# A change to a kernel

A Trainium2 kernel in raw Bass. Each change is traced through the code before it is run; then its result is given, and at the end why.

## The inputs

The reference program's inputs, by name, type and shape:

~~~text
x: float32 [2, 2048, 512]
ctx_1024: float32 [2, 77, 512]
mask_Bx1x1xS2_ff1: float32 [2, 1, 1, 77]
L0_xattn_wq: float32 [512, 512]
L0_xattn_bq: float32 [512]
L0_xattn_wk: float32 [512, 512]
L0_xattn_bk: float32 [512]
L0_xattn_wv: float32 [512, 512]
L0_xattn_bv: float32 [512]
L0_xattn_wo: float32 [512, 512]
L0_xattn_bo: float32 [512]
L0_ffn_w_q: float32 [512, 2048]
L0_ffn_bn_gamma: float32 [2048]
L0_ffn_bn_beta: float32 [2048]
L0_ffn_keys: float32 [8, 128, 2, 128]
L0_ffn_down_embed: float32 [16384, 512]
L0_ffn_up_embed: float32 [16384, 512]
~~~

## The kernel

This version passes the check below. Parts that the changes do not touch are left out, as marked.

~~~python
import math
from contextlib import ExitStack
import concourse.bass as bass
from concourse import mybir
F32 = mybir.dt.float32
BF16 = mybir.dt.bfloat16
U32 = mybir.dt.uint32
ALU = mybir.AluOpType
ACT = mybir.ActivationFunctionType
AX = mybir.AxisListType
P = 128
B, S, D = 2, 2048, 512
SK, H = 77, 16
HD = D // H
NT = B * S // P
TPB = S // P
KC = D // P
G = 4
GK = G * SK
PH, NK, TOP = 8, 128, 8
NM = 2 * PH
QD = NM * P
NPICK = PH * TOP
LN_EPS = 1e-5
BN_EPS = 1e-5
QSCALE = float(HD) ** -0.5
NCH = -(-H * SK // P)
CH = 3
FIRST_HEAD = [min(c * P // SK, H - CH) for c in range(NCH)]
VW = CH * HD
CHUNK_GROUPS = [range(c, min(c + 4, NCH)) for c in range(0, NCH, 4)]
NG = len(CHUNK_GROUPS)
SLOTS = 32
HALF = TOP // 2
HALVES = NPICK // HALF
GROUPS = SLOTS // HALF + 1
RING = 4
def xattn_peer(nc, x, x_T, ctxT, mask, wq, bq, wk, bk, wv, bv, v_keep, wo, bo,
# ... lines 39 to 41 left out
    with ExitStack() as persistent:
        def maker(stack, block=""):
            def sb(name, shape, dt=F32):
                return stack.enter_context(nc.sbuf_tensor(block + name, shape, dt))
            def ps(name, shape, dt=F32):
                return stack.enter_context(nc.psum_tensor(block + name, shape, dt))
            def sem(name):
                return stack.enter_context(nc.semaphore(block + name))
            return sb, ps, sem
# ... lines 51 to 86 left out
def attention_block(nc, make, banks, xsum, inv_tokens, x_v, x_T, ctxT, mask, wq, bq, wk, bk, wv, bv,
# ... lines 88 to 95 left out
    def early(parts, tiles, shape):
        first = [next(late) for _ in range(tiles)][0]
        n = math.prod(shape)
        names = " ".join("abc"[:len(shape)])
        return x2_all[0:parts, first * D:first * D + n]\
            .rearrange(f"p ({names}) -> p {names}", **dict(zip("abc", shape)))
# ... lines 102 to 126 left out
    Q_BANK, PROBT_BANK, ATT_BANK, OUT_BANK = 0, 4, 6, 7
    att_ps = banks[:, ATT_BANK, :].rearrange("p (c n) -> p c n", c=KC)
    out_ps = banks[:, OUT_BANK, :]
    V_BANK, K_BANK = 1, 4
    PACK_BANKS = (3, 1, 2, 4)
# ... lines 132 to 145 left out
    ev = {n: sem(n) for n in names}
    def wait(eng, name, count):
        if count > 0:
            eng.wait_ge(ev[name], count)
    def by_row(tile):
        view = tile.rearrange("p (g r) k -> p r g k", r=G)
        return [view[:, r] for r in range(G)]
    def score_bank(first, r):
        return banks[:, first + r, 0:KC * SK].rearrange("p (g k) -> p g k", g=KC)
    with nc.Block() as block:
        @block.sync
        def _(sp):
            def load_x(t):
                wait(sp, "x2_done", t - X_RING + 1)
                sp.dma_start(x_t[:, t % X_RING, :], x_v[t]).then_inc(x_in[t % X_RING], 16)
            def load_xT(t):
                wait(sp, "q_done", t - XT_RING + 1)
                sp.dma_start(xT_t[:, t % XT_RING], x_T[t]).then_inc(xT_in[t % XT_RING], 16)
            def load_chunks(w, slot, arrived):
                for c in range(KC):
                    sp.dma_start(attn_w[:, slot, c, :], w[c * P:(c + 1) * P, :]).then_inc(arrived[c], 16)
            sp.dma_start(ctx_sb[:, :, :], ctxT.rearrange("(c p) n -> p c n", p=P)).then_inc(ctx_in, 16)
            load_chunks(wk, 2, wk_in)
            load_chunks(wv, 3, wv_in)
            load_chunks(wq, 0, wq_in)
            sp.dma_start(keep_sb[:, :, :], v_keep).then_inc(keep_in, 16)
            load_xT(0)
            load_x(0)
            load_xT(1)
            load_x(1)
            sp.dma_start(attn_w[:, 1], wo.rearrange("(c p) n -> p c n", p=P)).then_inc(wo_in, 16)
            load_xT(2)
            load_x(2)
            load_x(3)
            for s in range(NT + 2):
                if s + 4 < NT:
                    load_x(s + 4)
                if s + 3 < NT:
                    load_xT(s + 3)
                if s >= 2:
                    b = s - 2
                    sp.wait_ge(ev["x2_done"], b + 1)
                    wait(sp, "xn2_done", b - X2_OUTS + 1)
                    sp.dma_start(x2_dram[b], x2_all[:, b * D:(b + 1) * D])\
                      .then_inc(x2_out[b % X2_OUTS], 16)
                if s < KC:
                    sp.dma_start(wq2[:, s, :], w_q[s * P:(s + 1) * P, :]).then_inc(w_in, 16)
                    some = slice(s * NM // KC, (s + 1) * NM // KC)
                    sp.dma_start(wq2T[:, some, :],
                                 w_qT.rearrange("(m p) n -> p m n", p=P)[:, some, :])\
                      .then_inc(w_in, 16)
            for i in range(X2_OUTS):
                sp.wait_ge(x2_out[i], 16 * (NT // X2_OUTS))
        @block.gpsimd
        def _(pool):
            def first_rstd(t):
                pool.wait_ge(ev["stats_eps"], t + 1)
                pool.tensor_tensor(rstd[:, t:t + 1], var_eps[:, t:t + 1], minus_half[:, 0:1], ALU.pow)\
                    .then_inc(ev["rstd_done"], 1)
            def add_bo(t):
                if t == 0:
                    pool.wait_ge(bo_in, 16)
                pool.wait_ge(ev["stats_done"], t + 1)
                x = x_t[:, t % X_RING, :]
                pool.tensor_tensor(x, x, bo_b[:, :], ALU.add).then_inc(ev["xr_bias"], 1)
            def second_rstd(b):
                pool.wait_ge(ev["stats2_eps"], b + 1)
                pool.tensor_tensor(rstd2[:, b:b + 1], var_eps2[:, b:b + 1], minus_half[:, 0:1], ALU.pow)\
                    .then_inc(ev["rstd2_done"], 1)
            def norm_x2(b):
                x2 = x2_all[:, b * D:(b + 1) * D]
                pool.wait_ge(ev["rstd2_done"], b + 1)
                pool.wait_ge(x2_out[b % X2_OUTS], (b // X2_OUTS + 1) * 16)
                pool.tensor_scalar(x2, x2, mean_var2[:, b, 0:1], rstd2[:, b:b + 1],
                                   ALU.subtract, ALU.mult).then_inc(ev["xn2_done"], 1)
                pool.wait_ge(ev["xn2_done"], b + 1)
                wait(pool, "xsum_done", b)
                pool.tensor_tensor(xsum, xsum, x2, ALU.add).then_inc(ev["xsum_done"], 1)
            pool.memset(ident[:, :], 0.0).then_inc(ev["ident_zero"], 1)
            pool.memset(minus_half[:, :], -0.5)
            pool.memset(ones[:, :], 1.0)
            pool.memset(centre[:, :], QSCALE / D).then_inc(ev["centre_made"], 1)
            pool.wait_ge(ev["ident_zero"], 1)
            pool.affine_select(out=ident[:, :], in_=ident[:, :], compare_op=ALU.not_equal, fill=1.0,
                               base=0, pattern=[[-1, P]], channel_multiplier=1)\
                .then_inc(ev["ident_made"], 1)
            pool.memset(xsum, 0.0)
            pool.memset(inv_tokens, 1.0 / (NT * P)).then_inc(ev["sums_ready"], 1)
            pool.wait_ge(ev["centre_made"], 1)
            pool.wait_ge(ev["sums_ready"], 1)
            first_rstd(0)
            add_bo(0)
            for s in range(NT + 3):
                if s + 1 < NT:
                    first_rstd(s + 1)
                if 0 <= s - 2 < NT:
                    second_rstd(s - 2)
                if s + 1 < NT:
                    add_bo(s + 1)
                if 0 <= s - 3 < NT:
                    norm_x2(s - 3)
        @block.vector
        def _(dve):
            def first_stats(t):
                dve.wait_ge(x_in[t % X_RING], (t // X_RING + 1) * 16)
                dve.bn_stats(stats[:, t % 2, :], x_t[:, t % X_RING, :]).then_inc(ev["stats_done"], 1)
                dve.wait_ge(ev["stats_done"], t + 1)
                dve.bn_aggr(mean_var[:, t, :], stats[:, t % 2, :]).then_inc(ev["stats_aggr"], 1)
                dve.wait_ge(ev["stats_aggr"], t + 1)
                dve.tensor_scalar(var_eps[:, t:t + 1], mean_var[:, t, 1:2], LN_EPS, None, ALU.add)\
                   .then_inc(ev["stats_eps"], 1)
            def keep_bias(b):
                to = by_row(score_bias[b])
                mb = mask_bias[:, b * SK:(b + 1) * SK].unsqueeze(1).to_broadcast([P, KC, SK])
                dve.wait_ge(ev["bias_done"], b + 1)
                for r in range(G):
                    dve.scalar_tensor_tensor(out=to[r], in0=score_bank(K_BANK, r), scalar=QSCALE, in1=mb,
                                             op0=ALU.mult, op1=ALU.add).then_inc(ev["bias_kept"], 1)
            def mask_scores(t):
# ... lines 265 to 275 left out
                dve.tensor_reduce(neg_max[:, t % 2, :], prob[:, t % 2], AX.X, ALU.max, negate=True)\
                   .then_inc(ev["max_done"], 1)
            def normalize(t, half):
                n = 2 * t + half
                some = slice(half * H // 2, (half + 1) * H // 2)
# ... lines 281 to 289 left out
            def residual(b):
                x2 = x2_all[:, b * D:(b + 1) * D]
                dve.wait_ge(ev["wo_done"], b + 1)
                dve.wait_ge(ev["xr_bias"], b + 1)
                dve.tensor_tensor(x2, out_ps, x_t[:, b % X_RING, :], ALU.add).then_inc(ev["x2_done"], 1)
                dve.wait_ge(ev["x2_done"], b + 1)
                dve.bn_stats(stats2[:, b % 2, :], x2).then_inc(ev["stats2_done"], 1)
# ... lines 297 to 301 left out
            def bias_values(b):
                dve.wait_ge(ev["v_made"], b + 1)
                dve.tensor_tensor(v_sb[:, b, :], banks[0:SK, V_BANK + b, :], bv_b, ALU.add)\
                   .then_inc(ev["v_biased"], 1)
            def pack_values():
                dve.wait_ge(keep_in, 16)
                for i, bank in enumerate(PACK_BANKS):
                    b, part = divmod(i, KC // B)
                    some = slice(part * chunks_a_bank, (part + 1) * chunks_a_bank)
                    dve.wait_ge(ev["packed"], i + 1)
                    dve.tensor_tensor(v_pack[:, b, some, :],
                                      banks[:, bank, 0:chunks_a_bank * VW]
                                      .rearrange("p (c n) -> p c n", n=VW),
                                      keep_sb[:, some, :], ALU.mult).then_inc(ev["pack_kept"], 1)
# ... lines 316 to 356 left out
        def _(act):
            def copy_qT(t):
                act.wait_ge(ev["q_done"], t + 1)
                wait(act, "score_done", t)
                act.activation(qT[:, :, :], banks[:, Q_BANK, :].rearrange("p (c n) -> p c n", c=KC),
                               ACT.Copy).then_inc(ev["qT_done"], 1)
            def exps(t, heads):
                for h in heads:
                    ins = act.activation(prob[:, t % 2, h, :], prob[:, t % 2, h, :], ACT.Exp,
                                         bias=neg_max[:, t % 2, h:h + 1])
                    if h % (H // 2) == H // 2 - 1:
                        ins.then_inc(ev["exp_done"], 1)
            def copy_probT(b, r):
                act.wait_ge(ev["probT_turned"], b * NG + r + 1)
                wait(act, "att_part", (b - 1) * NG + r + 1)
                n = len(CHUNK_GROUPS[r]) * P
                act.activation(probT[:, r, 0:n], banks[:, PROBT_BANK + r % 2, 0:n], ACT.Copy)\
                   .then_inc(ev["probT_done"], 1)
            def copy_attT(b):
                act.wait_ge(ev["att_part"], (b + 1) * NG)
                wait(act, "wo_done", b)
                act.activation(attT[:, :, :], att_ps, ACT.Copy).then_inc(ev["attT_done"], 1)
            act.dma_start(bk_sb[:, :], bk).then_inc(bk_in, 16)
            act.dma_start(bq_sb[:, :], bq).then_inc(bq_in, 16)
            act.dma_start(mask_bias[:, :], mask.partition_broadcast(P)).then_inc(mask_in, 16)
            act.dma_start(bv_b, bv.partition_broadcast(SK)).then_inc(bv_in, 16)
            act.dma_start(bo_b[:, :], bo.partition_broadcast(P)).then_inc(bo_in, 16)
            copy_qT(0)
            for s in range(NT + 1):
                now, back = s < NT, s >= 1
                if back:
                    copy_probT(s - 1, 0)
                    copy_probT(s - 1, 1)
                if now:
                    act.wait_ge(ev["max_done"], s + 1)
                    exps(s, range(0, 8))
                if back:
                    copy_probT(s - 1, 2)
                if now:
                    exps(s, range(8, 12))
                if back:
                    copy_attT(s - 1)
                if now:
                    exps(s, range(12, 14))
                if s + 1 < NT:
                    copy_qT(s + 1)
                if now:
                    exps(s, range(14, 16))
        @block.tensor
        def _(pe):
            def scores_of(first, queries, b):
                for g in range(KC):
                    for r in range(G):
                        rows = slice(r * HD, (r + 1) * HD)
                        mm = pe.matmul(score_bank(first, r)[:, g, :], queries[rows, g, :],
                                       k_sb[rows, g, b * SK:(b + 1) * SK], start=True, stop=True)
                return mm
            def project(t, js):
                for j in js:
                    if j == 0:
                        pe.wait_ge(xT_in[t % XT_RING], (t // XT_RING + 1) * 16)
                        wait(pe, "masked", (t - 1) * G + 1)
                    for c in range(KC):
                        mm = pe.matmul(banks[:, Q_BANK, j * P:(j + 1) * P],
                                       attn_w[:, 0, c, j * P:(j + 1) * P], xT_t[:, t % XT_RING, c, :],
                                       start=(c == 0), stop=(c == KC - 1))
                    if j == KC - 1:
                        mm.then_inc(ev["q_done"], 1)
            def score(t):
                pe.wait_ge(ev["qT_done"], t + 1)
                wait(pe, "masked", t * G)
                scores_of(0, qT, t // TPB).then_inc(ev["score_done"], 1)
            def turn_prob(b, r):
                pe.wait_ge(ev["normed"], 2 * b + (1 if r == 0 else 2))
                wait(pe, "probT_done", b * NG + (r - 1 if r >= 2 else 0))
                for i, c in enumerate(CHUNK_GROUPS[r]):
                    mm = pe.transpose(banks[:, PROBT_BANK + r % 2, i * P:(i + 1) * P],
                                      prob_pad[:, b % 2, c * P:(c + 1) * P], ident[:, :])
                mm.then_inc(ev["probT_turned"], 1)
# ... lines 436 to 449 left out
            def output(b, cs):
                if 0 in cs:
                    pe.wait_ge(ev["attT_done"], b + 1)
                    wait(pe, "x2_done", b)
                for c in cs:
                    mm = pe.matmul(out_ps, attT[:, c, :], attn_w[:, 1, c, :],
                                   start=(c == 0), stop=(c == KC - 1))
                if KC - 1 in cs:
                    mm.then_inc(ev["wo_done"], 1)
# ... lines 459 to 470 left out
            def make_values(b):
                for c in range(KC):
                    pe.wait_ge(wv_in[c], 16)
                    mm = pe.matmul(banks[0:SK, V_BANK + b, :], ctx_sb[:, c, b * SK:(b + 1) * SK],
                                   attn_w[:, 3, c, :], start=(c == 0), stop=(c == KC - 1))
                mm.then_inc(ev["v_made"], 1)
# ... lines 477 to 553 left out
def expert_block(nc, make, banks, table, x2_dram, out_v, keysT, gammaT, betaT, rows, wq2, wq2T, cov,
# ... lines 555 to 558 left out
    NQ = NM // 4
# ... lines 560 to 567 left out
    keys_sb = more_rows[:, :, :].rearrange("p s n -> p (s n)")[:, 0:QD]
    def four(n):
        g = n % GROUPS
        return more_rows if g == GROUPS - 1 else rows[:, g * HALF:(g + 1) * HALF, :]
# ... lines 572 to 575 left out
    diag = sb("diag", [P, RING, HALF, P])
# ... lines 577 to 581 left out
    HP = NPICK // 2
# ... lines 583 to 591 left out
    hid = sb("hid", [P, RING, HALF])
    act_h = sb("act_h", [P, RING, HALF])
# ... lines 594 to 597 left out
    out_ps = banks[:, 4:6, :]
# ... lines 599 to 601 left out
    ident_ps = bias_ps[:, 0:P]
    row_in = [sem(f"row_in{i}") for i in range(GROUPS)]
    x2_in = [sem(f"x2_in{i}") for i in range(2)]
    y_out = [sem(f"y_out{i}") for i in range(2)]
    keys_in = sem("keys_in")
    issued = sem("issued")
    ev = {n: sem(n) for n in """xn_done turned xnT_done scored seeded topped early_done shifted
        exp_done idx_done multiplied summed ident_kept gelu_done coef_done diag_done up_done y_done consts yw_done var_done
        mean_done var_eps rs_done scale_made offset_made offset_done raw_done normed scaled bias_done
        bias_kept a_done amat_done flagged offset_wide cov_kept act_kept mu_kept
        squared""".split()}
    def wait(eng, name, count):
        if not isinstance(count, int) or count > 0:
            eng.wait_ge(ev[name], count)
    def ring(t, par, half):
        return (half % 2) * 2 + par
    def run(step):
        for t in range(NT):
            step(t, t % 2, t // 2, min(3, NT - 1 - t), t == 0)
    with nc.Block() as block:
        @block.sync
        def _(sp):
            sp.dma_start(gamma[:, :], gammaT).then_inc(keys_in, 16)
            sp.dma_start(beta[:, :], betaT).then_inc(keys_in, 16)
            sp.dma_start(keys_sb[:, :], keysT).then_inc(keys_in, 16)
            def load(t, par, half):
                sp.dma_start(x2_t[:, bass.ts(ring(t, par, half), D)], x2_dram[t])\
                  .then_inc(x2_in[par], 16)
            def store(t, par, half):
                wait(sp, "y_done", t + 1)
                sp.dma_start(out_v[t], x2_t[:, bass.ts(ring(t, par, half), D)])\
                  .then_inc(y_out[par], 16)
            load(0, 0, 0)
            load(1, 1, 0)
            sp.wait_ge(x2_in[0], 16)
            load(2, 0, 1)
            sp.wait_ge(x2_in[1], 16)
            load(3, 1, 1)
            store(0, 0, 0)
            with sp.Fori(0, NT // 2 - 2) as half:
                for par in range(2):
                    t = half * 2 + par
                    if par == 0:
                        store_t, store_half = t + 1, half
                    else:
                        store_t, store_half = t + 1, half + 1
                    sp.wait_ge(y_out[par], (half + 1) * 16)
                    load(t + 4, par, half + 2)
                    store(store_t, 1 - par, store_half)
            for t in range(NT - 3, NT):
                store(t, t % 2, t // 2)
            for par in range(2):
                sp.wait_ge(y_out[par], 16 * (NT // 2))
        @block.gpsimd
        def _(pool):
            pool.iota(iota_u[:, :], pattern=[[1, TOP]], base=0, channel_multiplier=0)\
                .then_inc(ev["consts"], 1)
            for q in range(NM // 4):
                some = slice(4 * q, 4 * q + 4)
                wait(pool, "var_eps", q + 1)
                pool.tensor_tensor(rs[:, some], var[:, some], minus_half[:, some], ALU.pow)\
                    .then_inc(ev["rs_done"], 1)
            for n in range(NT * HALVES):
                t, j = divmod(n, HALVES)
                if j % (HALVES // 2) == 0:
                    wait(pool, "idx_done", t * 2 + j // (HALVES // 2) + 1)
                if n >= GROUPS:
                    wait(pool, "up_done", n + 1 - GROUPS)
                if n == 6:
                    wait(pool, "amat_done", NM)
                pool.sem_inc(issued, 1)
                for k in range(HALF):
                    at = j * HALF + k
                    pool.indirect_dma_start(
                        four(n)[:, k, :], None, table[:, :],
                        bass.IndirectOffsetOnAxis(ap=idx[:, t % 2, at:at + 1], axis=0))\
                        .then_inc(row_in[n % GROUPS], 16)
        @block.vector
        def _(dve):
# ... lines 681 to 693 left out
            def norm_queries(q):
                wait(dve, "raw_done", q + 1)
                wait(dve, "scored", q - 1)
                wait(dve, "offset_done", q + 1)
                for i in range(4):
                    m = 4 * q + i
                    at = slice((q % 2 * 4 + i) * P, (q % 2 * 4 + i + 1) * P)
                    dve.tensor_scalar(q_norm[:, at], q_ps[:, q % 2, i * P:(i + 1) * P],
                                      scale[:, m:m + 1], offset[:, m:m + 1], ALU.mult, ALU.add)\
                       .then_inc(ev["normed"], 1)
            def keep_moments(j):
                own, beside = slice(j * P, (j + 1) * P), slice((j + 1) * P, D)
                dve.tensor_scalar(cov[:, j, own], banks[:, j, own], 1.0 / (NT * P), None, ALU.mult)
                dve.tensor_scalar(cov[:, j, beside], banks[:, j, beside], 2.0 / (NT * P), None, ALU.mult)\
                   .then_inc(ev["cov_kept"], 1)
            def query_moments():
# ... lines 710 to 713 left out
                for m in range(NM):
# ... lines 715 to 734 left out
                    if m % 4 == 1 and m > 4:
                        fold(m // 4 - 1)
            def normed_into(out, t, par, half):
                return dve.tensor_scalar(
                    out, x2_t[:, bass.ts(ring(t, par, half), D)],
                    mean_var2[:, bass.ds(t, 1), 0:1].rearrange("p a b -> p (a b)"),
                    rstd2[:, bass.ds(t, 1)], ALU.subtract, ALU.mult)
            def norm(t, par, half):
                dve.wait_ge(x2_in[par], (half + 1) * 16)
                wait(dve, "turned", t)
                normed_into(xn[:, :], t, par, half).then_inc(ev["xn_done"], 1)
            def norm_again(t, par, half):
                return normed_into(xn_ps[:, par, :], t, par, half)
            HH = PH // 2
            def top_values(q):
                for i in range(4):
                    m = 4 * q + i
                    ins = dve.max(top_s[:, m * TOP:(m + 1) * TOP],
                                  score_ps[:, q % 2, i * NK:(i + 1) * NK])
                return ins
            def top_places(q):
                for i in range(4):
                    m = 4 * q + i
                    h = m // 2
                    ins = dve.max_index(top_i[:, h // HH, m % 2, h % HH, :],
                                        top_s[:, m * TOP:(m + 1) * TOP],
                                        score_ps[:, q % 2, i * NK:(i + 1) * NK])
                return ins
            s4 = top_s[:, :].rearrange("p (h a k) -> p a h k", a=2, h=PH)
            flat_sums = sums[:, :, :, :].rearrange("p h a b -> p h (a b)")
            def pair_sums(d):
                heads = slice(d * HH, (d + 1) * HH)
                return dve.tensor_tensor(
                    sums[:, :, :, :], s4[:, 0, heads].unsqueeze(3).to_broadcast([P, HH, TOP, TOP]),
                    s4[:, 1, heads].unsqueeze(2).to_broadcast([P, HH, TOP, TOP]), ALU.add)
            def pair_best(d):
                for i in range(HH):
                    ins = dve.max(best[:, d * HH + i, :], flat_sums[:, i, :])
                return ins
            def pair_places(d):
                for i in range(HH):
                    h = d * HH + i
                    ins = dve.max_index(best_i[:, h * TOP:(h + 1) * TOP], best[:, h, :],
                                        flat_sums[:, i, :])
                return ins
            def shift_best():
                return dve.tensor_tensor(expo[:, :, :], best[:, :, :],
                                         best[:, :, 0:1].to_broadcast([P, PH, TOP]), ALU.subtract)
            def exp_sum():
                return dve.tensor_reduce(esum[:, :], expo[:, :, :], AX.X, ALU.add)
            def exp_inverse():
                return dve.reciprocal(esum[:, :], esum[:, :])
            def weights(par):
                return dve.tensor_tensor(prob[:, par, :].rearrange("p (h k) -> p h k", h=PH),
                                         expo[:, :, :],
                                         esum[:, :].unsqueeze(2).to_broadcast([P, PH, TOP]), ALU.mult)
            flat_places = where_i[:, :, :].rearrange("p a n -> p (a n)")
            flat_onehot = onehot[:, :, :, :].rearrange("p a n j -> p (a n) j")
            onehot4 = onehot[:, :, :, :].rearrange("p a (h k) j -> p (a h) k j", k=TOP)
            def split_places(d):
                half_picks = slice(d * HP, (d + 1) * HP)
                dve.tensor_scalar(where_i[:, 0, :], best_i[:, half_picks], 3, None,
                                  ALU.logical_shift_right)
                return dve.tensor_scalar(where_i[:, 1, :], best_i[:, half_picks], TOP - 1, None,
                                         ALU.bitwise_and)
            def mark_places():
                return dve.tensor_tensor(flat_onehot,
                                         flat_places.unsqueeze(2).to_broadcast([P, 2 * HP, TOP]),
                                         iota_f[:, :].unsqueeze(1).to_broadcast([P, 2 * HP, TOP]),
                                         ALU.is_equal)
            def keep_marked(d):
                places = top_i[:, d].rearrange("p a h j -> p (a h) j")
                return dve.tensor_tensor(onehot4, onehot4,
                                         places.unsqueeze(2).to_broadcast([P, PH, TOP, TOP]), ALU.mult)
            def pick_marked():
                return dve.tensor_reduce(picked[:, :, :].rearrange("p a n -> p (a n)"), flat_onehot,
                                         AX.X, ALU.add)
            def indices(par, d):
                return dve.scalar_tensor_tensor(out=idx[:, par, d * HP:(d + 1) * HP],
                                                in0=picked[:, 0, :], scalar=float(NK),
                                                in1=picked[:, 1, :], op0=ALU.mult, op1=ALU.add)\
                   .then_inc(ev["idx_done"], 1)
            def products(t, par, j):
                down = four(t * HALVES + j)[:, :, 0:D]
                return dve.tensor_tensor(
                    down, down, xn_ps[:, par, :].unsqueeze(1).to_broadcast([P, HALF, D]), ALU.mult)
            def coefficients(t, par, j):
                wait(dve, "gelu_done", t * HALVES + j + 1)
                dve.tensor_tensor(coef[:, j % RING, :], act_h[:, j % RING, :],
                                  prob[:, par, j * HALF:(j + 1) * HALF], ALU.mult)\
                   .then_inc(ev["coef_done"], 1)
            def diagonals(t, j):
                wait(dve, "coef_done", t * HALVES + j + 1)
                wait(dve, "up_done", t * HALVES + j + 1 - RING)
                dve.tensor_tensor(diag[:, j % RING, :, :],
                                  ident_ps.unsqueeze(1).to_broadcast([P, HALF, P]),
                                  coef[:, j % RING, :].unsqueeze(2).to_broadcast([P, HALF, P]),
                                  ALU.mult).then_inc(ev["diag_done"], 1)
            def finish(t, par, half):
                wait(dve, "up_done", (t + 1) * HALVES)
                x2 = x2_t[:, bass.ts(ring(t, par, half), D)]
                dve.tensor_tensor(x2, out_ps[:, par, :], x2, ALU.add).then_inc(ev["y_done"], 1)
            def step(t, par, half, more, first):
                for j in range(HALVES):
                    n = t * HALVES + j
                    dve.wait_ge(row_in[n % GROUPS], (n // GROUPS + 1) * 64)
                    made_products = products(t, par, j)
                    if first and j == 0:
                        made_products.then_inc(ev["multiplied"], 1)
                    if j in (4, 6, 11, 14) and more >= 2:
                        wait(dve, "scored", (t + 2) * NQ + (4, 6, 11, 14).index(j) + 1)
                    if j > 0:
                        coefficients(t, par, j - 1)
                    elif not first:
                        coefficients(t - 1, 1 - par, HALVES - 1)
                    if j == 0:
                        if more >= 1:
                            top_places(3)
                    if j == 1:
                        if more >= 1:
                            split_places(0)
                        if not first:
                            indices(par, 1)
                    if j == 2 and more >= 1:
                        pair_sums(1)
                    if j == 3 and more >= 1:
                        mark_places()
                    if j == 4:
                        if more >= 2:
                            top_values(0)
                        if more >= 1:
                            pair_best(1)
                    if j == 5:
                        if more >= 1:
                            keep_marked(0)
                        if not first:
                            finish(t - 1, 1 - par, half + par - 1)
                    if j == 6:
                        if more >= 2:
                            top_values(1)
                        if more >= 1:
                            pair_places(1)
                            shift_best()
                    if j == 7:
                        if more >= 2:
                            top_places(0)
                        if more >= 1:
                            pick_marked()
                    if j == 8 and more >= 1:
                        split_places(1)
                        norm_again(t + 1, 1 - par, half + par)
                    if j == 9:
                        if more >= 2:
                            top_places(1)
                        if more >= 1:
                            indices(1 - par, 0)
                    if j == 10 and more >= 1:
                        mark_places()
                        exp_sum()
                    if j == 11 and more >= 2:
                        top_values(2)
                        pair_sums(0)
                    if j == 12:
                        if more >= 1:
                            keep_marked(1)
                            exp_inverse()
                        if more >= 3:
                            norm(t + 3, 1 - par, half + par + 1)
                    if j == 13 and more >= 2:
                        pair_best(0)
                    if j == 14 and more >= 2:
                        top_values(3)
                        top_places(2)
                    if j == 15:
                        if more >= 1:
                            pick_marked()
                            weights(1 - par)
                        if more >= 2:
                            pair_places(0)
                    if j > 0:
                        diagonals(t, j - 1)
                    elif not first:
                        diagonals(t - 1, HALVES - 1)
            made = 0
            def now(ins):
                nonlocal made
                ins.then_inc(ev["early_done"], 1)
                made += 1
                wait(dve, "early_done", made)
            def top(t, q):
                wait(dve, "scored", t * NQ + q + 1)
                now(top_values(q))
                top_places(q).then_inc(ev["topped"], 1)
            wait(dve, "consts", 1)
            dve.tensor_copy(iota_f[:, :], iota_u[:, :])
            query_moments()
            norm_queries(0)
            fold(NQ - 1)
            for q in range(1, NQ):
                norm_queries(q)
                top(0, q - 1)
            top(0, NQ - 1)
            wait(dve, "topped", NQ)
            for d in range(2):
                now(pair_sums(d))
# ... lines 940 to 945 left out
                indices(0, d)
            shift_best().then_inc(ev["shifted"], 1)
            norm(1, 1, 0)
            wait(dve, "normed", NM)
            wait(dve, "raw_done", NQ)
            now(norm_again(0, 0, 0))
            wait(dve, "exp_done", 1)
# ... lines 953 to 956 left out
            top(1, 1)
            wait(dve, "topped", NQ + 2)
            now(pair_sums(0))
            now(pair_best(0))
            now(pair_places(0))
            top(1, 2)
            wait(dve, "scored", 2 * NQ)
            now(top_values(3))
            norm(2, 0, 1)
# ... lines 966 to 968 left out
            diagonals(NT - 1, HALVES - 1)
            finish(NT - 1, 1, NT // 2 - 1)
        @block.scalar
        def _(act):
            def turned(t, par):
                wait(act, "turned", t + 1)
                wait(act, "scored", (t - 1) * NQ)
                act.activation(xnT[:, par], turn_ps[:, :, :], ACT.Copy).then_inc(ev["xnT_done"], 1)
            def seed(q):
                act.activation(score_ps[:, q % 2, :], bias_row[:, q * 512:(q + 1) * 512], ACT.Copy)\
                   .then_inc(ev["seeded"], 1)
            def exponents():
                return act.activation(expo[:, :, :], expo[:, :, :], ACT.Exp)
            def sums_of_products(t, j):
                for k in range(HALF):
                    down = four(t * HALVES + j)[:, k, 0:D]
                    ins = act.activation(down, down, ACT.Copy, accum_out=hid[:, j % RING, k:k + 1])
                ins.then_inc(ev["summed"], 1)
            def step(t, par, half, more, first):
                for j in range(HALVES):
                    if first and j == 0:
                        wait(act, "multiplied", 1)
                    else:
                        wait(act, "coef_done", t * HALVES + j)
                    sums_of_products(t, j)
                    wait(act, "summed", t * HALVES + j + 1)
                    act.activation(act_h[:, j % RING, :], hid[:, j % RING, :], ACT.Gelu_apprx_tanh)\
                       .then_inc(ev["gelu_done"], 1)
                    if j in (1, 8, 10) and more >= 2:
                        seed((1, 8, 10).index(j) + 1)
                    if j == 15 and more >= 3:
                        seed(0)
                        turned(t + 3, 1 - par)
                    if j == 7 and more >= 1:
                        exponents()
            def keep_moments(j):
                own, beside = slice(j * P, (j + 1) * P), slice((j + 1) * P, D)
                ins = act.activation(cov[:, j, own], banks[:, j, own], ACT.Copy, scale=1.0 / (NT * P))
                if j < KC - 1:
                    ins = act.activation(cov[:, j, beside], banks[:, j, beside], ACT.Copy,
                                         scale=2.0 / (NT * P))
                ins.then_inc(ev["act_kept"], 1)
            keep_moments(0)
            keep_moments(3)
            act.activation(mu_row, banks[:, 7, :], ACT.Copy).then_inc(ev["mu_kept"], 1)
            turned(0, 0)
            def scale_keys(m):
                wait(act, "offset_done", m // 4 + 1)
                wait(act, "a_done", m - 1)
                act.activation(keys_scaled[:, m % 2, :], keys_sb[:, m * P:(m + 1) * P], ACT.Copy,
                               scale=scale[:, m:m + 1]).then_inc(ev["scaled"], 1)
            def widen_offset(m):
                wait(act, "offset_done", m // 4 + 1)
                wait(act, "bias_done", m - 1)
                act.activation(offset_wide[:, m % 2, :], ident[:, :], ACT.Identity, scale=0.0,
                               bias=offset[:, m:m + 1]).then_inc(ev["offset_wide"], 1)
# ... lines 1025 to 1044 left out
            turned(1, 1)
            wait(act, "bias_kept", NQ)
            wait(act, "flagged", 2)
            for q in range(NQ):
                wait(act, "topped", NQ + q - 1)
                seed(q)
            wait(act, "topped", NQ + 3)
            seed(0)
            turned(2, 0)
# ... lines 1054 to 1056 left out
        def _(pe):
            def queries_times_cov():
                pe.wait_ge(w_in, 32 * KC)
                for m in range(NM):
                    wait(pe, "var_done", m - 1)
                    for j in range(KC):
                        if m == 0:
                            if j in (0, 3):
                                wait(pe, "act_kept", 1 + j // 3)
                            else:
                                wait(pe, "cov_kept", j)
                        mm = pe.matmul(y_ps[:, m % 2, j * P:D], wq2[:, j, m * P:(m + 1) * P],
                                       cov[:, j, j * P:D], start=(j == 0), stop=(j == KC - 1),
                                       skip_group_check=True)
                    mm.then_inc(ev["yw_done"], 1)
            def raw_queries(q):
                wait(pe, "xnT_done", 1)
                wait(pe, "normed", 4 * (q - 1))
                for i in range(4):
                    m = 4 * q + i
                    for c in range(KC):
                        mm = pe.matmul(q_ps[:, q % 2, i * P:(i + 1) * P],
                                       wq2[:, c, m * P:(m + 1) * P], xnT[:, 0, c, :],
                                       start=(c == 0), stop=(c == KC - 1))
                mm.then_inc(ev["raw_done"], 1)
            def first_scores(q):
                pe.wait_ge(keys_in, 48)
                wait(pe, "topped", q - 1)
                for i in range(4):
                    m = 4 * q + i
                    at = slice((q % 2 * 4 + i) * P, (q % 2 * 4 + i + 1) * P)
                    wait(pe, "normed", m + 1)
                    mm = pe.matmul(score_ps[:, q % 2, i * P:(i + 1) * P], q_norm[:, at],
                                   keys_sb[:, m * P:(m + 1) * P], start=True, stop=True)
                mm.then_inc(ev["scored"], 1)
            def score_matrix(m):
                wait(pe, "offset_wide", m + 1)
# ... lines 1094 to 1098 left out
                wait(pe, "scaled", m + 1)
                wait(pe, "var_done", min(NM, NM - 1 + m))
                wait(pe, "amat_done", m - 1)
                for c in range(KC):
# ... lines 1103 to 1105 left out
                mm.then_inc(ev["a_done"], 1)
            def turn(t):
                wait(pe, "xn_done", t + 1)
                wait(pe, "xnT_done", t)
                for c in range(KC):
                    mm = pe.transpose(turn_ps[:, c, :], xn[:, c * P:(c + 1) * P], ident[:, :])
                mm.then_inc(ev["turned"], 1)
            def flag(q):
                wait(pe, "topped", q + 3)
                pe.matmul(score_ps[:, q, :], ident[:, :], amat[:, 0, 0:512], start=True, stop=True)\
                  .then_inc(ev["flagged"], 1)
            def score(t, par, q, c):
                if c == 0:
                    if q == 0:
                        wait(pe, "xnT_done", t + 1)
                    wait(pe, "seeded", (t - 1) * NQ + q + 1)
                mm = pe.matmul(score_ps[:, q % 2, :], xnT[:, par, c, :],
                               amat[:, c, q * 512:(q + 1) * 512], start=False, stop=(c == KC - 1),
                               skip_group_check=True)
                if c == KC - 1:
                    mm.then_inc(ev["scored"], 1)
            def step(t, par, half, more, first):
                chunk_at = {0: 0, 2: 1, 8: 2, 11: 3}
                for j in range(HALVES):
                    if j == 14 and more >= 3:
                        turn(t + 3)
                    if more >= 2:
                        for c in range(2):
                            if j in chunk_at:
                                score(t + 2, par, chunk_at[j], c)
                            if j - 1 in chunk_at:
                                score(t + 2, par, chunk_at[j - 1], 2 + c)
                    if j == 0:
                        wait(pe, "y_done", t - 1)
                    wait(pe, "diag_done", t * HALVES + j + 1)
                    for k in range(HALF):
                        mm = pe.matmul(out_ps[:, par, :], diag[:, j % RING, k, :],
                                       four(t * HALVES + j)[:, k, D:2 * D],
                                       start=(j == 0 and k == 0),
                                       stop=(j == HALVES - 1 and k == HALF - 1))
                    mm.then_inc(ev["up_done"], 1)
            queries_times_cov()
            wait(pe, "mu_kept", 1)
            turn(0)
            for q in range(NQ):
                raw_queries(q)
                if q > 0:
                    first_scores(q - 1)
            first_scores(NQ - 1)
            for m in range(NM):
                score_matrix(m)
            wait(pe, "amat_done", NM)
            for q in range(2):
                flag(q)
            turn(1)
            for q in range(NQ):
                for c in range(KC):
                    score(1, 1, q, c)
            turn(2)
            run(step)
def chunk_columns(np):
    keep = np.zeros((P, NCH, VW), np.float32)
    for c, first in enumerate(FIRST_HEAD):
        for r in range(min(P, H * SK - c * P)):
            h = (c * P + r) // SK - first
            keep[r, c, h * HD:(h + 1) * HD] = 1.0
    return keep
def kernel(x, ctx_1024, mask_Bx1x1xS2_ff1, L0_xattn_wq, L0_xattn_bq, L0_xattn_wk, L0_xattn_bk,
# ... lines 1174 to 1202 left out
    aps = [nc.dram_tensor(f"in_{n}", v.shape, mybir.dt.from_np(v.dtype), kind="ExternalInput").ap()
           for n, v in arrays.items()]
    x2_dram = nc.dram_tensor("x2_dram", (NT, P, D), F32, kind="Internal").ap()
    out = nc.dram_tensor("out_y", (B, S, D), F32, kind="ExternalOutput").ap()
# ... lines 1207 to 1210 left out
~~~

## The check

Each version is built for the chip and then run in the instruction-level simulator with its race detector on. The run must end, and the outputs must be finite and agree with the reference within bounds. A version can fail by a data race, a semaphore race, a deadlock, NaN or inf, wrong values, a read of memory that it has not written, or a refusal by the build. The simulator fills memory that was never written with NaN and refuses most reads of bytes that still belong to an earlier tile. The race detector takes semaphore waits and drains, with what follows from them, as order. Queue order serves between TensorE's matmuls and transposes, except in the row-tile case below; on another engine it does not order a compute instruction's write after an earlier compute instruction's read, whatever the distance. It also counts as data races, when nothing orders them, two engines on one PSUM bank and 32-partition quadrant, reads included; two matmuls from different row tiles of one tiling mode into one bank and quadrant; and two Pool instructions in which different Q7 cores both read or both write the same 16 partitions, the cores being counted from each operand's start partition. A wait on an engine's compute instruction covers its earlier compute instructions. Most reads of SBUF or PSUM bytes last written under another tensor's name are refused, padding included.

## Change 1, to the kernel above

~~~diff
--- before.py
+++ after.py
@@ -615,9 +615,14 @@
             eng.wait_ge(ev[name], count)
     def ring(t, par, half):
         return (half % 2) * 2 + par
+    AHEAD = 3
+    def begin(c):
+        return (c - 2) * HALVES + 4 - (AHEAD - max(0, AHEAD - max(0, c - 2)))
+    def choosing(n):
+        return [(c, n - begin(c)) for c in range(max(1, n // HALVES), min(NT, n // HALVES + 4))]
     def run(step):
-        for t in range(NT):
-            step(t, t % 2, t // 2, min(3, NT - 1 - t), t == 0)
+        for n in range(NT * HALVES):
+            step(n, *divmod(n, HALVES))
     with nc.Block() as block:
         @block.sync
         def _(sp):
@@ -834,87 +839,84 @@
                 wait(dve, "up_done", (t + 1) * HALVES)
                 x2 = x2_t[:, bass.ts(ring(t, par, half), D)]
                 dve.tensor_tensor(x2, out_ps[:, par, :], x2, ALU.add).then_inc(ev["y_done"], 1)
-            def step(t, par, half, more, first):
-                for j in range(HALVES):
-                    n = t * HALVES + j
-                    dve.wait_ge(row_in[n % GROUPS], (n // GROUPS + 1) * 64)
-                    made_products = products(t, par, j)
-                    if first and j == 0:
-                        made_products.then_inc(ev["multiplied"], 1)
-                    if j in (4, 6, 11, 14) and more >= 2:
-                        wait(dve, "scored", (t + 2) * NQ + (4, 6, 11, 14).index(j) + 1)
-                    if j > 0:
-                        coefficients(t, par, j - 1)
-                    elif not first:
-                        coefficients(t - 1, 1 - par, HALVES - 1)
-                    if j == 0:
-                        if more >= 1:
-                            top_places(3)
-                    if j == 1:
-                        if more >= 1:
-                            split_places(0)
-                        if not first:
-                            indices(par, 1)
-                    if j == 2 and more >= 1:
-                        pair_sums(1)
-                    if j == 3 and more >= 1:
-                        mark_places()
-                    if j == 4:
-                        if more >= 2:
-                            top_values(0)
-                        if more >= 1:
-                            pair_best(1)
-                    if j == 5:
-                        if more >= 1:
-                            keep_marked(0)
-                        if not first:
-                            finish(t - 1, 1 - par, half + par - 1)
-                    if j == 6:
-                        if more >= 2:
-                            top_values(1)
-                        if more >= 1:
-                            pair_places(1)
-                            shift_best()
-                    if j == 7:
-                        if more >= 2:
-                            top_places(0)
-                        if more >= 1:
-                            pick_marked()
-                    if j == 8 and more >= 1:
-                        split_places(1)
-                        norm_again(t + 1, 1 - par, half + par)
-                    if j == 9:
-                        if more >= 2:
-                            top_places(1)
-                        if more >= 1:
-                            indices(1 - par, 0)
-                    if j == 10 and more >= 1:
-                        mark_places()
-                        exp_sum()
-                    if j == 11 and more >= 2:
-                        top_values(2)
-                        pair_sums(0)
-                    if j == 12:
-                        if more >= 1:
-                            keep_marked(1)
-                            exp_inverse()
-                        if more >= 3:
-                            norm(t + 3, 1 - par, half + par + 1)
-                    if j == 13 and more >= 2:
-                        pair_best(0)
-                    if j == 14 and more >= 2:
-                        top_values(3)
-                        top_places(2)
-                    if j == 15:
-                        if more >= 1:
-                            pick_marked()
-                            weights(1 - par)
-                        if more >= 2:
-                            pair_places(0)
-                    if j > 0:
-                        diagonals(t, j - 1)
-                    elif not first:
-                        diagonals(t - 1, HALVES - 1)
+            def choice(c, k):
+                par = c % 2
+                if k == -8 and c > 2:
+                    norm(c, par, c // 2)
+                if k == 0:
+                    top_values(0)
+                if k == 2:
+                    top_values(1)
+                if k == 4:
+                    top_places(0)
+                if k == 5:
+                    top_places(1)
+                if k == 7:
+                    pair_sums(0)
+                if k == 8:
+                    top_values(2)
+                if k == 9:
+                    pair_best(0)
+                if k == 10:
+                    top_values(3)
+                    top_places(2)
+                if k == 11:
+                    pair_places(0)
+                if k == 12:
+                    top_places(3)
+                if k == 13:
+                    split_places(0)
+                if k == 14:
+                    pair_sums(1)
+                if k == 15:
+                    mark_places()
+                if k == 16:
+                    pair_best(1)
+                if k == 17:
+                    keep_marked(0)
+                if k == 18:
+                    pair_places(1)
+                    shift_best()
+                if k == 19:
+                    pick_marked()
+                    split_places(1)
+                if k == 21:
+                    indices(par, 0)
+                    mark_places()
+                if k == 22:
+                    exp_sum()
+                if k == 23:
+                    keep_marked(1)
+                if k == 24:
+                    exp_inverse()
+                if k == 25:
+                    pick_marked()
+                if k == 27:
+                    indices(par, 1)
+                    weights(par)
+            def step(n, t, j):
+                par = t % 2
+                dve.wait_ge(row_in[n % GROUPS], (n // GROUPS + 1) * 64)
+                made_products = products(t, par, j)
+                if n == 0:
+                    made_products.then_inc(ev["multiplied"], 1)
+                for c, k in choosing(n):
+                    if k in (0, 2, 8, 10):
+                        dve.wait_ge(ev["scored"], c * NQ + (0, 2, 8, 10).index(k) + 1)
+                if j > 0:
+                    coefficients(t, par, j - 1)
+                elif t > 0:
+                    coefficients(t - 1, 1 - par, HALVES - 1)
+                for c, k in choosing(n):
+                    choice(c, k)
+                if j == 5 and t > 0:
+                    finish(t - 1, 1 - par, (t - 1) // 2)
+                if j == 8 and t + 1 < NT:
+                    norm_again(t + 1, 1 - par, (t + 1) // 2)
+                if j > 0:
+                    diagonals(t, j - 1)
+                elif t > 0:
+                    diagonals(t - 1, HALVES - 1)
             made = 0
             def now(ins):
                 nonlocal made
@@ -984,22 +986,21 @@
                     down = four(t * HALVES + j)[:, k, 0:D]
                     ins = act.activation(down, down, ACT.Copy, accum_out=hid[:, j % RING, k:k + 1])
                 ins.then_inc(ev["summed"], 1)
-            def step(t, par, half, more, first):
-                for j in range(HALVES):
-                    if first and j == 0:
-                        wait(act, "multiplied", 1)
-                    else:
-                        wait(act, "coef_done", t * HALVES + j)
-                    sums_of_products(t, j)
-                    wait(act, "summed", t * HALVES + j + 1)
-                    act.activation(act_h[:, j % RING, :], hid[:, j % RING, :], ACT.Gelu_apprx_tanh)\
-                       .then_inc(ev["gelu_done"], 1)
-                    if j in (1, 8, 10) and more >= 2:
-                        seed((1, 8, 10).index(j) + 1)
-                    if j == 15 and more >= 3:
-                        seed(0)
-                        turned(t + 3, 1 - par)
-                    if j == 7 and more >= 1:
+            def step(n, t, j):
+                if n == 0:
+                    act.wait_ge(ev["multiplied"], 1)
+                else:
+                    act.wait_ge(ev["coef_done"], n)
+                sums_of_products(t, j)
+                act.wait_ge(ev["summed"], n + 1)
+                act.activation(act_h[:, j % RING, :], hid[:, j % RING, :], ACT.Gelu_apprx_tanh)\
+                   .then_inc(ev["gelu_done"], 1)
+                for c, k in choosing(n):
+                    if k == -5 and c > 2:
+                        turned(c, c % 2)
+                    if k in (-4, -2, 5, 6) and (c > 2 or k > -4):
+                        seed((-4, -2, 5, 6).index(k))
+                    if k == 19:
                         exponents()
             def keep_moments(j):
                 own, beside = slice(j * P, (j + 1) * P), slice((j + 1) * P, D)
@@ -1124,26 +1125,24 @@
                                skip_group_check=True)
                 if c == KC - 1:
                     mm.then_inc(ev["scored"], 1)
-            def step(t, par, half, more, first):
-                chunk_at = {0: 0, 2: 1, 8: 2, 11: 3}
-                for j in range(HALVES):
-                    if j == 14 and more >= 3:
-                        turn(t + 3)
-                    if more >= 2:
-                        for c in range(2):
-                            if j in chunk_at:
-                                score(t + 2, par, chunk_at[j], c)
-                            if j - 1 in chunk_at:
-                                score(t + 2, par, chunk_at[j - 1], 2 + c)
-                    if j == 0:
-                        wait(pe, "y_done", t - 1)
-                    wait(pe, "diag_done", t * HALVES + j + 1)
-                    for k in range(HALF):
-                        mm = pe.matmul(out_ps[:, par, :], diag[:, j % RING, k, :],
-                                       four(t * HALVES + j)[:, k, D:2 * D],
-                                       start=(j == 0 and k == 0),
-                                       stop=(j == HALVES - 1 and k == HALF - 1))
-                    mm.then_inc(ev["up_done"], 1)
+            def step(n, t, j):
+                score_at = {-3: 0, -1: 1, 6: 2, 8: 3}
+                for c, k in choosing(n):
+                    if k == -6 and c > 2:
+                        turn(c)
+                    for part in range(2):
+                        if k - part in score_at:
+                            score(c, c % 2, score_at[k - part], 2 * part)
+                            score(c, c % 2, score_at[k - part], 2 * part + 1)
+                if j == 0:
+                    wait(pe, "y_done", t - 1)
+                pe.wait_ge(ev["diag_done"], n + 1)
+                for k in range(HALF):
+                    mm = pe.matmul(out_ps[:, t % 2, :], diag[:, j % RING, k, :],
+                                   four(n)[:, k, D:2 * D],
+                                   start=(j == 0 and k == 0),
+                                   stop=(j == HALVES - 1 and k == HALF - 1))
+                mm.then_inc(ev["up_done"], 1)
             queries_times_cov()
             wait(pe, "mu_kept", 1)
             turn(0)
~~~

### Trace

1. Hunks in order.
- Helpers: `AHEAD = 3`, `begin(c)` and `choosing(n)`. `run` now steps n over `NT * HALVES`. These only change indices.
- Vector: `choice(c, k)` replaces the j branches. It touches `top_s`, `top_i`, `sums`, `best`, `best_i`, `where_i`, `onehot`, `picked`, `idx`, `expo`, `esum`, `prob`, `xn` and the `score_ps` reads. The new Vector step uses semaphores `scored`, `coef_done`, `gelu_done`, `idx_done`, among others.
- Scalar: `turned`, `seed` and `exponents` move to k numbers. They touch `xnT`, `score_ps`, `expo`.
- Tensor: `turn` and `score` move to k numbers. They write `turn_ps`, `score_ps`.

2. Indices. HALVES = 64 / 4 = 16 and NT = 32. begin(1) = -12, begin(2) = 4, begin(3) = 19, begin(4) = 34, begin(5) = 49, then 16 more per tile.
`choosing(0)` gives (1,12), (2,-4), (3,-19). At n = 15 tile 1 has k = 27. At n = 76 tile 5 has k = 27, with t = 4 and c = 5 inside range(4, 8). k = -8 for c = 5 is n = 41, t = 2, with c = 5 = t + 3 inside the range. For c = 31, begin is 465 and k = 27 falls at 492, below 512. Every k used is visited once; the range drops none.

3. Does the Scalar seed overwrite scores still being read? `seed(2)` at k = 5 takes bank half 0, last read by `top_places(0)` at k = 4. `act.wait_ge(ev["coef_done"], n)` is met by the Vector coefficients of step n, which follow the choices of step n-1, so k = 4 is covered. `seed(3)` at k = 6 follows `top_places(1)` at k = 5 the same way.
For the next tile at distance 15, `seed(0)` at its k = -4 is k = 11 of this one, after `top_places(2)` at k = 10. `seed(1)` at -2 is k = 13, after `top_places(3)` at 12. These close on that `coef_done` wait.

4. Can the engines wait in a circle? PE issues step m after diag_done m, which comes from Vector step m. For `top_values(2)` at k = 8 the scores are issued in PE steps k = 6 and 7. The last of these needs diag_done from Vector step k = 7, which precedes the wait.
`turn(c)` at k = -6 needs `norm` at k = -8, and `turned` at k = -5 needs that turn and the previous tile's `scored`, issued by k = 9 of that tile (k = -6 or -7 here, before the turn in ascending c). No cycle appears.

5. The PE's reads of `xnT[:, par]` and the count `(t - 1) * NQ` in `turned` keep their meaning, since the scores still come tile by tile, those of a tile in q order. Seeds for c = 2 skip only k = -4, matching the `seed(0)` issued before the run. For c > 2 all four are issued. Counts agree.

6. What orders one Vector choice after another? No choice waits by itself. In step n the sequence is products, `scored` waits, `coefficients`, choices, `finish` or `norm_again`, `diagonals`.
`coefficients` waits gelu_done n. That comes from Scalar step n-1, which waited coef_done n-1, incremented in Vector step n-1 before that step's choices. So this wait does not cover the choices of step n-1.
`diagonals` in step n does `wait(dve, "coef_done", t * HALVES + j)` in effect, which is n. Its increment follows the choices of step n-1, so from there on these are complete. The next choices issued are those of step n+1. A dependent choice therefore needs a distance of two steps or more.

7. The distances within a tile:
- `top_values` to `top_places`: 0 to 4, 2 to 5, 8 to 10, 10 to 12.
- `pair_sums(0)` 7, `pair_best(0)` 9, `pair_places(0)` 11, `split_places(0)` 13, `mark_places` 15, `keep_marked(0)` 17, `pick_marked` 19, `indices` 21. All are two apart.
- `pair_sums(1)` 14, `pair_best(1)` 16, `pair_places(1)` 18, and `split_places(1)` 19. This last distance is one.
- `mark_places` 21, `keep_marked(1)` 23, `pick_marked` 25, `indices` 27. All two.
- `exp_sum` 22, `exp_inverse` 24, `weights` 27.

8. Does the pair 18 and 19 share bytes? `pair_places(1)` writes `best_i[:, h * TOP:(h + 1) * TOP]` for h = 4..7, columns 32 to 63. `split_places(1)` reads `best_i[:, half_picks]` with HP = 32, d = 1, again columns 32 to 63. This is a read after a write of identical bytes. In the earlier version the two stood at j = 6 and j = 8, two apart.

9. Is there another wait between them? For tile 1, k = 18 is n = 6 and k = 19 is n = 7. After the write at n = 6, `diagonals` waits coef_done 6, issued before the write, and up_done 2.
At n = 7 come row_in, which the Pool releases on older up_done, and gelu_done 7. Scalar step 6 gave that after coef_done 6, again before the write. Tile 2 has k = 3 at n = 7, so no `scored` wait applies. On Vector, `coef_done` 7 is awaited only in the `diagonals` after `split_places(1)`. Nothing orders the pair.

10. Could Vector queue order serve? The Trainium skill's VectorE page says the DRAIN does not make a same-engine read after write safe and that a semaphore is one remedy. It also reports that one intervening Vector op removed the stale read on silicon, and several stand here, so the values may well be right. The check, however, counts waits and drains as order, and none that covers the write lies between.

11. Remaining places. Next-tile reuse at distance 15: `top_i` for d = 0 is rewritten at k = 19 after the read at 17, and for d = 1 at k = 25 after the read at 23. `sums` is rewritten at 22 after 18, and `best` at 24 after 18. All at least two. `exponents` on Scalar at k = 19 waits coef_done after `shift_best` at 18, and `exp_sum` at 22 follows a later gelu_done. `idx` and `prob` parities are free by then. Aliases among PSUM names are in left-out lines and are not judged.

12. Weighing. The scores, seeds and waits close. One fault remains: `split_places(1)` reads `best_i` one step after `pair_places(1)` wrote it, on every tile in the run, with no wait that covers the write. The forecast is a data race first reported at n = 7. The remaining doubt is whether the detector accepts a distant read after write on the Vector queue.

Verdict before the run: it fails with a data race (chance of passing: 21 in 100).

### Result

The version failed with a data race.

~~~text
RaceCondition: Single-core race (core 0)
READ(expert_best_i) without proper synchronization with prior op WRITE(expert_best_i) which is DVE instruction #851, but this READ is only synchronized with DVE instructions through #850.
Prior Instruction I-13738 : DVE MaxIndex out=[dt.uint32@expert_best_i_set+32:[[64, 128], [1, 8]]] in=[dt.float32@expert_best_set+32:[[64, 128], [1, 8]], dt.float32@expert_sums_set:[[256, 128], [1, 64]]] 
Current Instruction I-13755 : DVE TensorScalarPtr out=[dt.uint32@expert_where_i_set:[[64, 128], [1, 32]]] in=[dt.uint32@expert_best_i_set+32:[[64, 128], [1, 32]], 3] op0=AluOpType.logical_shift_right reverse0=False op1=AluOpType.bypass reverse1=False apply_transpose=False is_tensor_scalar_addr=False is_scalar_tensor_tensor=False is_tensor_tensor_scan=False negate_second_output=False 
~~~

## Trying a fix

Steps 7 to 9 of the trace found this fault. The WRITE is a `MaxIndex` of `pair_places(1)` at k = 18, on `expert_best_i` from column 32. The READ is the shift in `split_places(1)` at k = 19. It needs DVE instruction #851, but its waits reach only #850. For these two choices, with the existing waits, two steps are required.

~~~diff
--- before.py
+++ after.py
@@ -867,14 +867,12 @@
                 if k == 13:
                     split_places(0)
-                if k == 14:
                     pair_sums(1)
                 if k == 15:
                     mark_places()
-                if k == 16:
                     pair_best(1)
                 if k == 17:
                     keep_marked(0)
+                    pair_places(1)
                 if k == 18:
-                    pair_places(1)
                     shift_best()
                 if k == 19:
~~~

The second half's chain becomes `pair_sums(1)` 13, `pair_best(1)` 15, `pair_places(1)` 17, `split_places(1)` 19, each two steps apart. `sums` is rewritten two steps after `pair_places(0)` at 11, and `shift_best` at 18 still follows `best` by three. Operations newly sharing a step touch different tensors. No count or space changes. The remaining risk is a second fault behind this one, in left-out setup lines or shared PSUM names. Chance of passing: 85 in 100.

The patched version passed the check.

The run confirms that the respaced chain passes the check, and so that it reports no second fault behind this one; the patched version was not run on a chip. It cures the fault: the existing wait on `coef_done` now covers the write before the read. It adds no wait and gives up no overlap or part of the change. "still follows `best` by three" is false in "still": before the patch the distance was two, from 16 to 18.

## Why change 1 failed

The rule is that waits and drains give order between two Vector instructions, while queue order does not; it comes from the check and the message. Before the change, j = 6 and j = 8 kept this pair two steps apart.

On a chip (not run), the Trainium skill's VectorE page measured one intervening Vector op removing the stale read; `shift_best`, `diagonals`, `products` and `coefficients` intervene, so harm is unlikely.

The trace in hindsight. The forecast was right. Steps 6 to 9 decided it: the one-step distance, the shared columns, and no covering wait.

Step 2 is false in "Every k used is visited once; the range drops none": with begin(1) = -12, tile 1 starts at k = 12, so its k = 0 to 11 never come up in the run; the code before the run chooses for it. Step 9 is false in "which the Pool releases on older up_done" for n = 7: GROUPS is 9 and that wait needs `n >= GROUPS`. Step 4 is false in "the previous tile's `scored`": the count `(t - 1) * NQ` in `turned` is met by the scores of tiles 0 to t - 2, the last of which used the same half of `xnT`. Step 6 is too broad in "needs a distance of two steps or more": a `scored` wait at k = 8 or 10 also covers the choices one step back, through `diag_done` and the Tensor steps, but no such wait falls in the step with k = 19. Step 6 is also false in "No choice waits by itself": `norm`, the choice at k = -8, waits for `x2_in` and `turned`, though never between k = 18 and k = 19 of a tile. None of these touches the finding.

The result settles the doubt of steps 10 and 12: the detector does not accept queue order here. Step 11 left PSUM aliases unjudged, as left out; the patched version passed, so the check reports no fault there.

To carry over. When Vector work is respread over pipeline steps, work out how many steps back the waits reach and check against that the distance of every two accesses to the same bytes of which at least one is a write, including links between two chains such as `pair_places(1)` to `split_places(1)`.
